# A change to a kernel

A Trainium2 kernel in raw Bass. Each change is traced through the code before it is run; then its result is given, and at the end why.

## The inputs

From the reference program:

~~~python
kernel_name = 'mk_metaformer_d1_conv_nchw256_r4_5e6be4'
~~~

The reference program's inputs, by name, type and shape:

~~~text
x: float32 [8, 64, 16, 16]
L0_conv_w_qkv: float32 [192, 64]
L0_conv_w_dw: float32 [192, 1, 5, 5]
L0_conv_w_pw: float32 [24, 8, 8]
L0_conv_w_proj: float32 [64, 128]
L0_conv_bn_gamma: float32 [64]
L0_conv_bn_beta: float32 [64]
L0_conv_bn_mean: float32 [64]
L0_conv_bn_var: float32 [64]
L0_ffn_Wg: float32 [64, 8]
L0_ffn_bg: float32 [8]
L0_ffn_W1: float32 [8, 64, 256]
L0_ffn_b1: float32 [8, 256]
L0_ffn_W2: float32 [8, 256, 64]
L0_ffn_b2: float32 [8, 64]
~~~

## The kernel

This version passes the check below. Parts that the changes do not touch are left out, as marked.

~~~python
from contextlib import ExitStack
import concourse.bass as bass
from concourse import mybir
import numpy as np
F32 = mybir.dt.float32
F32R = mybir.dt.float32r
ALU = mybir.AluOpType
ACT = mybir.ActivationFunctionType
AX = mybir.AxisListType
B, C, H, W = 8, 64, 16, 16
N = H * W
G, I = 24, 8
# ... lines 13 to 15 left out
HEADS = 16
HD = HEADS * I
HH = HD // 2
KW = HH + 1
NW = HD + HEADS
E, HID, KC = 8, 256, 2
PAIRS = B // 2
# ... lines 23 to 28 left out
C_PAR = C_HEAD + HEADS
# ... lines 30 to 51 left out
def build(nc, x, w_qkv, w_dw, w_pw, w_proj, vectors, wg, w1, b1, w2, b2, consts, select, out):
    ctx = ExitStack()
    with ctx:
        def sb(name, shape, dt=F32):
            return ctx.enter_context(nc.sbuf_tensor(name, shape, dt))
        def sem(name):
            return ctx.enter_context(nc.semaphore(name))
        X = sb("X", [128, 4 * N])
        CEN = sb("CEN", [128, 128])
        IDT = sb("IDT", [128, 128])
        CST = sb("CST", [128, C_END])
# ... lines 63 to 69 left out
        VEC = sb("VEC", [128, 4 * C + E])
        WG = sb("WG", [128, E])
        W1 = sb("W1", [128, E * HID])
        B1 = sb("B1", [128, E * KC])
# ... lines 74 to 80 stand in the diff
        WPS = sb("WPS", [128, 2, C])
        WPM = sb("WPM", [128, 1])
        WGS = sb("WGS", [128, 2, E], F32R)
        WT = sb("WT", [2 * OF_PART * E, PARTS, N])
# ... lines 85 to 96 left out
        MS = sb("MS", [128, 16, 3 * HD])
        MSQ = sb("MSQ", [128, PAIRS, 3, 8, BLOCK, I])
        HEADWISE = sb("HEADWISE", [128, 3 * 2 * 640 + 2 * 4 * 512])
        QP = HEADWISE[:, 0:3840].rearrange("p (q g s j t) -> p q g s j t", q=3, g=2, s=PAIRS, j=5)
        CV = HEADWISE[:, 3840:].rearrange("p (n r t) -> p n r t", n=2, r=4)
        XB = sb("XB", [128, 2, 16, C])
        XBM = sb("XBM", [128, 16])
        SQ2 = sb("SQ2", [128, 2, TILES, C + 1])
        KR = sb("KR", [128, PAIRS, 4, HD])
        VM = sb("VM", [128, PAIRS, 2, 4, 2, KW])
# ... lines 107 to 127 left out
        ATT = late(2, TILES, HD)
# ... lines 129 to 136 left out
                else hidden_more[:, slot - IN_MS, :]
        WH = W1[:, 0:2 * PT].rearrange("p (k t) -> p k t", k=2)
        outs = XP[:, :].rearrange("p (s n) -> p s n", s=PAIRS)
        PAR = CST[:, C_PAR:C_PAR + 2]
# ... lines 141 to 153 stand in the diff
        TOKEN_BANK = 5
        GATE_BANKS = 1, 4
        QUAD = 4
        WEIGHTED, ADDED_BY_POOL = 6, 4
        x_in, dw_in = [sem("x_in_0"), sem("x_in_1")], sem("dw_in")
        cst_in, sel_in, pw_in, wq_in = sem("cst_in"), sem("sel_in"), sem("pw_in"), sem("wq_in")
        ones_made, ident_made, centre_made = sem("ones_made"), sem("ident_made"), sem("centre_made")
        vec_in, w1_in, w2_in = sem("vec_in"), sem("w1_in"), sem("w2_in")
        b1_in, b2_in, wp_in = sem("b1_in"), sem("b2_in"), sem("wp_in")
        warm_set = sem("warm_set")
        pads_set = sem("pads_set")
        pwq_made, zeros_set = sem("pwq_made"), sem("zeros_set")
        rs_ready, rs_copied = sem("rs_ready"), sem("rs_copied")
        tokens_up, stats_done = sem("tokens_up"), sem("stats_done")
        wqc_ready, wqc_copied = sem("wqc_ready"), sem("wqc_copied")
        xp_v, xp_s, xp_p = sem("xp_v"), sem("xp_s"), sem("xp_p")
        var_ready, dev1_ready, r1_ready = sem("var_ready"), sem("dev1_ready"), sem("r1_ready")
        qkv_ready, scaled_v, scaled_s = sem("qkv_ready"), sem("scaled_v"), sem("scaled_s")
# ... lines 172 to 178 stand in the diff
        second_by_v, second_by_s = sem("second_by_v"), sem("second_by_s")
        sq2_wanted, sq2_ready = sem("sq2_wanted"), sem("sq2_ready")
        v2_ready, r2_ready = sem("v2_ready"), sem("r2_ready")
        xh_ready, hi_ready = sem("xh_ready"), sem("hi_ready")
        a_filled, a_read = ([sem(f"a_{k}{s}") for s in range(PAIRS)] for k in ("filled", "read"))
        b_filled, b_read = ([sem(f"b_{k}{s}") for s in range(PAIRS)] for k in ("filled", "read"))
        A_KV, A_NUM, A_ATTT, A_XT = 1, 2, 3, 4
        B_QT, B_NUM, B_PROJ = 1, 2, 3
        gate_ready, gate_read = sem("gate_ready"), sem("gate_read")
        gap_ready, exp_ready, wdn_ready = sem("gap_ready"), sem("exp_ready"), sem("wdn_ready")
        turned, wt_read, tokens_read, wt_out = sem("turned"), sem("wt_read"), sem("tokens_read"), sem("wt_out")
        wb_in = [[sem(f"wb_in_{slot}{ep}") for ep in range(E // 2)] for slot in range(2)]
        h_ready, gelu_done, w2_done, y_read = sem("h_ready"), sem("gelu_done"), sem("w2_done"), sem("y_read")
        out_ready, stored, added = sem("out_ready"), sem("stored"), sem("added")
        wh_in, weighted, biased = sem("wh_in"), sem("weighted"), sem("biased")
        v_chain = sem("v_chain")
        def in_token_order(k, first, last):
            pixels = slice(first, last)
            return (XP[:, 512 * k:512 * k + 512].rearrange("p (r q t) -> p r q t", q=4, r=4)[:, pixels],
                    X[:, 512 * k:512 * k + 512].rearrange("p (t q r) -> p r q t", q=4, r=4)[:, pixels])
        def pixel(j, rows):
            return XP[rows, 128 * j:128 * j + 128]
        def qkv_heads(j, h):
            pair, xr = divmod(j, 4)
            return (MSQ[:, 2 * h + pair, :, :, (xr + 2) % 4, :].rearrange("p q h i -> p h q i"),
                    PS[:, QKV_BANKS[j // 2][h], QKV * (j % 2):QKV * (j % 2) + QKV]
# ... lines 205 to 211 left out
        def second_half(s, kind):
            return PS[:, BACK_BANKS[s], :].rearrange("p (x k c) -> p k x c", k=2, x=4)[:, kind]
        def second_of_q(s, part):
            return (MS[:, 4 * s:4 * s + 4, HH:HD],
                    PS[:, BACK_Q_BANKS[s], :].rearrange("p (x k c) -> p k x c", k=2, x=4)[:, part])
        def head_columns(n, g):
            return PS[:, TURNED_BANKS[n][g], :].rearrange("p (s t) -> p s t", s=PAIRS)
        def blocks(n, g, first):
            return QP[:, 2 - n, g, :, first:first + 4, :].rearrange("p s j t -> p s (j t)")
        def masked_v(s, b):
            return (VM[:, s, 0, :, b, 0:HH].rearrange("p x (h i) -> p x h i", h=8), first_half(s, 2), PAR[:, b:b + 1])
# ... lines 223 to 225 left out
        def band_factors(q, g):
            return (BANDS[:, DY * (2 * q + g):DY * (2 * q + g) + DY, :]
                    .rearrange("p d (x o) -> p d x o", o=I),
                    RS[:, :, 3 * DY * g + DY * q:3 * DY * g + DY * q + DY].rearrange("p x d -> p d x").unsqueeze(3)
# ... lines 230 to 234 left out
        def _(sp):
            sp.dma_start(X[:, 0:2 * N], x[:, 0:2 * N]).then_inc(x_in[0], 16)
            sp.dma_start(X[:, 2 * N:4 * N], x[:, 2 * N:4 * N]).then_inc(x_in[1], 16)
            for h in range(2):
                sp.dma_start(WQ[C * h:C * h + C, :], w_qkv).then_inc(wq_in, 16)
            sp.dma_start(PW[:, :, :].rearrange("p g o -> p (g o)"),
                         w_pw.unsqueeze(0).broadcast_to([W, I, QKV])).then_inc(pw_in, 16)
            sp.dma_start(CST[:, :], consts).then_inc(cst_in, 16)
            sp.dma_start(VEC[:, :], vectors.unsqueeze(0).broadcast_to([128, 4 * C + E])).then_inc(vec_in, 16)
# ... lines 244 to 267 left out
            def spread_over_hidden():
                sp.wait_ge(w_low, 3)
                for k in range(2):
                    sp.dma_start(WH[:, k, :].rearrange("p (b n) -> p b n", b=2),
                                 spread[PAIRS - 1].rearrange("(b e) n -> e b n", b=2)[WEIGHTED + k].unsqueeze(0)
                                 .broadcast_to([128, 2, N])).then_inc(wh_in, 16)
# ... lines 274 to 289 left out
        def _(pool):
            pool.memset(WARM[:, :], 0.0).then_inc(warm_set, 1)
            pool.memset(IDT[:, :], 1.0).then_inc(ones_made, 1)
            pool.wait_ge(ones_made, 1)
            pool.affine_select(out=IDT[:, :], in_=IDT[:, :], pattern=[[1, 128]], compare_op=ALU.is_equal, fill=0.0,
# ... lines 295 to 314 left out
            pool.tensor_copy(VM[:, :, :, :, :, HH].rearrange("p s h r b -> p (s h r) b"),
                             PAR.unsqueeze(1).broadcast_to([128, 8 * PAIRS, 2])).then_inc(ones_set, 1)
# ... lines 317 to 325 left out
            for n in range(3):
                for g in range(2):
                    pool.tensor_tensor(*band_factors(2 - n, g), ALU.mult).then_inc(band_p, 1)
            pool.wait_ge(vec_in, 16)
            pool.tensor_scalar(INV[:, 0, :], VEC[:, 3 * C:4 * C], BN_EPS, None, ALU.add).then_inc(bn_guarded, 1)
            pool.wait_ge(bn_guarded, 1)
            pool.tensor_tensor(INV[:, 1, 0:C // 2], INV[:, 0, 0:C // 2], HALF[:, 0:C // 2], ALU.pow).then_inc(inv_ready, 1)
            pool.tensor_tensor(INV[:, 1, C // 2:C], INV[:, 0, C // 2:C], HALF[:, C // 2:C], ALU.pow).then_inc(inv_ready, 1)
            pool.wait_ge(scaled_v, 8)
            pool.wait_ge(scaled_s, 8)
            for s in range(PAIRS):
# ... lines 337 to 342 stand in the diff
            def exponential(part):
                tiles = SOFTMAX_PARTS[part]
                pool.wait_ge(gap_ready, part + 1)
                pool.tensor_tensor(GAP[:, 1, tiles], EULER[:, tiles], GAP[:, 0, tiles], ALU.pow).then_inc(exp_ready, 1)
# ... lines 347 to 354 left out
            for e in range(ADDED_BY_POOL):
# ... lines 356 to 358 left out
                pool.tensor_tensor(outs[:, s, :], outs[:, s, :], WY[:, e % 4, :], ALU.add).then_inc(added, 1)
        @block.scalar
        def _(act):
# ... lines 362 to 365 left out
            act.activation(*in_token_order(0, 3, 4), ACT.Copy).then_inc(xp_s, 1)
            act.wait_ge(x_in[1], 16)
            act.activation(*in_token_order(1, 2, 4), ACT.Copy).then_inc(xp_s, 1)
            def scale_qkv(j, h):
                act.wait_ge(qkv_ready, j // 2 + 1)
                to, of = qkv_heads(j, h)
                act.activation(to, of, ACT.Copy, scale=R1[:, j, h:h + 1]).then_inc(scaled_s, 1)
            def copy_rs():
                act.wait_ge(rs_ready, 1)
                act.activation(RS[:, :, :].rearrange("p x d -> p (x d)"), PS[:, RS_BANK, 0:SHIFTS * 2 * 3 * DY], ACT.Copy)\
                    .then_inc(rs_copied, 1)
# ... lines 377 to 385 stand in the diff
            def place_own(n, g):
                act.wait_ge(heads_turned, 2 * n + g + 1)
                act.activation(blocks(n, g, 0), head_columns(n, g), ACT.Copy, scale=CST[:, C_OWN:C_OWN + 1]).then_inc(qp_s, 1)
            def take_conv(n):
                for r in (2, 3):
                    act.wait_ge(conv_ready, 4 * n + r + 1)
                    act.activation(CV[:, n, r, :], PS[:, CONV_BANKS[n][r], :], ACT.Copy).then_inc(cv_s, 1)
            def split_high():
                act.preload_act_table(ACT.Gelu)
                act.wait_ge(w1_in, 64)
                act.activation(W1H[:, :], W1[:, :], ACT.Copy).then_inc(w_high, 1)
                act.activation(WGS[:, 0, :], WG[:, :], ACT.Copy).then_inc(w_high, 1)
            def first_k(s):
                act.activation(KR[:, s, :, 0:HH].rearrange("p x (h i) -> p x h i", h=8), first_half(s, 1), ACT.Relu)\
                    .then_inc(k_first, 1)
            def second_heads(s):
                act.wait_ge(back_turned, s + 1)
                for b in range(2):
                    act.activation(VM[:, s, 1, :, b, 0:HH], second_half(s, 0), ACT.Copy, scale=PAR[:, b:b + 1])
                act.activation(KR[:, s, :, HH:HD], second_half(s, 1), ACT.Relu).then_inc(second_by_s, 1)
# ... lines 406 to 410 left out
            act.wait_ge(scaled_s, 8)
            for s in range(PAIRS):
                first_k(s)
# ... lines 414 to 430 stand in the diff
                    act.wait_ge(b_filled[s - 2], B_NUM)
                for b in range(2):
                    i = act.activation(
                        QT[:, s % 2, b, :].rearrange("p (y q r) -> p r q y", q=4, r=4),
                        PS[:, CHAIN_BANK[s] + 1, :].rearrange("p (r q b y) -> p b r q y", r=4, q=4, b=2)[:, b],
                        ACT.Relu)
                i.then_inc(b_read[s], 1)
            def copy_attt(s):
                act.wait_ge(a_filled[s], A_ATTT)
                if s >= 2:
                    act.wait_ge(b_filled[s - 2], B_PROJ)
                act.activation(ATTT[:, s % 2, :], PS[:, CHAIN_BANK[s], :], ACT.Copy).then_inc(a_read[s], 1)
            def square_xc(s):
                act.wait_ge(sq2_wanted, s + 1)
                if s >= 2:
                    act.wait_ge(v2_ready, s - 1)
                act.activation(SQ2[:, s % 2, :, 0:C], XC2[:, s % 2], ACT.Square, scale=C ** -0.5).then_inc(sq2_ready, 1)
            def copy_xs(s):
                act.wait_ge(a_filled[s], A_XT)
                act.activation(XS[:, s, :], PS[:, CHAIN_BANK[s], :], ACT.Copy).then_inc(a_read[s], 1)
            def read_tokens(s):
                act.wait_ge(turned, s + 1)
                if s % OF_PART == 0:
                    act.activation(WT[:, s // OF_PART, :], PS[0:2 * OF_PART * E, TOKEN_BANK, N:2 * N], ACT.Copy)\
                        .then_inc(wt_read, 1)
                act.activation(outs[:, s, :], PS[:, TOKEN_BANK, 0:N], ACT.Copy).then_inc(tokens_read, 1)
            def gelu(s, e):
                for k in range(KC * e, KC * e + KC):
                    n = KC * E * s + k
                    act.wait_ge(h_ready, n + 1)
                    if n >= HRING:
                        act.wait_ge(w2_done, (n - HRING) // KC + 1)
# ... lines 463 to 477 stand in the diff
            gelu(0, 1)
            copy_xs(1)
            gelu(0, 2)
            square_xc(3)
            gelu(0, 3)
            copy_xs(2)
# ... lines 484 to 487 left out
            copy_xs(3)
# ... lines 489 to 499 left out
        def _(dve):
            chain = [0]
            def link(i):
                chain[0] += 1
                i.then_inc(v_chain, 1)
                dve.wait_ge(v_chain, chain[0])
# ... lines 506 to 508 left out
            def statistics(k):
                for jp in (2 * k, 2 * k + 1):
                    dve.wait_ge(tokens_up, jp + 1)
                    for n in range(4):
                        i = dve.bn_stats(STATS[:, 4 * jp + n, :], PS[:, STATS_BANKS[jp], C * n:C * n + C])
# ... lines 514 to 519 left out
            dve.tensor_tensor(VAR1[:, 0, :], STATS[:, :, 1], STATS[:, :, 4], ALU.subtract)
            link(dve.tensor_tensor(VAR1[:, 1, :], STATS[:, :, 2], STATS[:, :, 5], ALU.add))
            link(dve.scalar_tensor_tensor(out=VAR1[:, 2, :], in0=VAR1[:, 0, :], scalar=0.25, in1=VAR1[:, 0, :],
                                          op0=ALU.mult, op1=ALU.mult))
            dve.scalar_tensor_tensor(out=VAR1[:, 3, :], in0=VAR1[:, 1, :], scalar=1.0 / C, in1=VAR1[:, 2, :],
                                     op0=ALU.mult, op1=ALU.add).then_inc(var_ready, 1)
            dve.wait_ge(var_ready, 1)
            dve.wait_ge(dev1_ready, 1)
            link(dve.reciprocal(NWT[:, 0, :], DEV1[:, :]))
            link(dve.scalar_tensor_tensor(out=NWT[:, 1, :], in0=VAR1[:, 3, :], scalar=LN_C_EPS, in1=NWT[:, 0, :],
                                          op0=ALU.add, op1=ALU.mult))
            link(dve.scalar_tensor_tensor(out=NWT[:, 2, :], in0=NWT[:, 1, :], scalar=-0.5, in1=NWT[:, 0, :],
                                          op0=ALU.mult, op1=ALU.mult))
            dve.scalar_tensor_tensor(out=R1[:, :, :].rearrange("p j h -> p (j h)"), in0=NWT[:, 2, :], scalar=1.5,
                                     in1=NWT[:, 0, :], op0=ALU.add, op1=ALU.mult).then_inc(r1_ready, 1)
            dve.wait_ge(r1_ready, 1)
            def scale_qkv(j):
                dve.wait_ge(qkv_ready, j // 2 + 1)
                to, of = qkv_heads(j, 0)
                dve.tensor_scalar(to, of, R1[:, j, 0:1], None, ALU.mult).then_inc(scaled_v, 1)
            for j in range(8):
                scale_qkv(j)
            def place_before(n, g):
                dve.wait_ge(qp_s, 2 * n + g + 1)
                dve.wait_ge(zeros_set, 1)
                dve.scalar_tensor_tensor(out=blocks(n, g, 1), in0=head_columns(n, g), scalar=CST[:, C_BEFORE:C_BEFORE + 1],
                                         in1=blocks(n, g, 1), op0=ALU.mult, op1=ALU.add).then_inc(qp_v, 1)
            def take_conv(n):
                for r in (0, 1):
                    dve.wait_ge(conv_ready, 4 * n + r + 1)
                    dve.tensor_copy(CV[:, n, r, :], PS[:, CONV_BANKS[n][r], :]).then_inc(cv_v, 1)
            def split_low(part):
                cols = slice(E * HID // 2 * part, E * HID // 2 * (part + 1))
                dve.tensor_tensor(W1L[:, cols], W1[:, cols], W1H[:, cols].bitcast(F32), ALU.subtract).then_inc(w_low, 1)
            def first_v(s):
                for b in range(2):
                    dve.tensor_scalar(*masked_v(s, b), None, ALU.mult).then_inc(v_first, 1)
            def second_heads(s):
                dve.wait_ge(back_turned, s + 1)
                for b in range(2):
                    dve.tensor_scalar(VM[:, s, 1, :, b, 0:HH], second_half(s, 0), PAR[:, b:b + 1], None, ALU.mult)
                dve.tensor_scalar(KR[:, s, :, HH:HD], second_half(s, 1), 0.0, None, ALU.max).then_inc(second_by_v, 1)
            def second_q(s):
                dve.wait_ge(q_placed, s + 1)
                to, of = second_of_q(s, 1)
                dve.tensor_tensor(to, of, to, ALU.add).then_inc(q_added, 1)
            def normalisation():
                dve.wait_ge(inv_ready, 2)
# ... lines 568 to 592 stand in the diff
                place_before(n, 1)
# ... lines 594 to 608 stand in the diff
                    dve.wait_ge(b_filled[s - 2], B_NUM)
                kv = PS[:, CHAIN_BANK[s], 0:2 * KW].rearrange("p (b v) -> p b v", b=2)
                own = CST[:, C_HEAD:C_HEAD + HEADS].unsqueeze(1)
                for half in range(2):
                    rows, heads = slice(HH * half, HH * half + HH), slice(8 * half, 8 * half + 8)
                    dve.tensor_tensor(KV[rows, s % 2, :, rows].rearrange("p b (h v) -> p b h v", v=I),
                                      kv[rows, :, 0:HH].rearrange("p b (h v) -> p b h v", v=I),
                                      own[rows, :, heads].unsqueeze(3).broadcast_to([HH, 2, 8, I]), ALU.mult)
                dve.tensor_tensor(KV[:, s % 2, :, HD:NW], kv[:, :, HH:KW].broadcast_to([128, 2, HEADS]),
                                  own.broadcast_to([128, 2, HEADS]), ALU.mult).then_inc(a_read[s], 1)
            def attend(s):
                dve.wait_ge(a_filled[s], A_NUM)
                dve.wait_ge(b_filled[s], B_NUM)
                nd = PS[:, CHAIN_BANK[s]:CHAIN_BANK[s] + 2, 0:2 * NW].rearrange("p k (t v) -> p k t v", t=2)
                link(dve.tensor_scalar(DEN[:, 0, :, :].rearrange("p (k t) h -> p k t h", k=2), nd[:, :, :, HD:NW],
                                       ATT_EPS, None, ALU.add))
                link(dve.reciprocal(DEN[:, 1, :, :].rearrange("p t h -> p (t h)"),
                                    DEN[:, 0, :, :].rearrange("p t h -> p (t h)")))
                if s >= 2:
                    dve.wait_ge(a_filled[s - 2], A_ATTT)
                for k, read in enumerate((a_read[s], b_read[s])):
                    dve.tensor_tensor(
                        ATT[:, s % 2, 2 * k:2 * k + 2, :].rearrange("p t (h v) -> p t h v", v=I),
                        nd[:, k, :, 0:HD].rearrange("p t (h v) -> p t h v", v=I),
                        DEN[:, 1, 2 * k:2 * k + 2, :].unsqueeze(3).broadcast_to([128, 2, HEADS, I]), ALU.mult)\
                        .then_inc(read, 1)
            def projected(s):
                return PS[:, CHAIN_BANK[s] + 1, :].rearrange("p (t k c) -> p k t c", t=TILES, k=2)
            def centre(s):
# ... lines 638 to 640 left out
                dve.tensor_tensor(XC2[:, s % 2], projected(s)[:, 1], XB[:, 1, TILES * s:TILES * s + TILES, :], ALU.add)\
                    .then_inc(sq2_wanted, 1)
            def whole(s):
                dve.tensor_tensor(X2[:, 2 * s:2 * s + 2].rearrange("p h b c -> p b h c"),
                                  projected(s)[:, 0].rearrange("p (b h) c -> p b h c", b=2),
                                  XB[:, 0, TILES * s:TILES * s + TILES, :].rearrange("p (b h) c -> p b h c", b=2),
                                  ALU.add).then_inc(b_read[s], 1)
            def variance(s):
                dve.wait_ge(sq2_ready, s + 1)
                dve.tensor_reduce(SM[:, s, 0, :], SQ2[:, s % 2], AX.X, ALU.add).then_inc(v2_ready, 1)
            def scale(s):
                dve.wait_ge(r2_ready, s + 1)
                dve.wait_ge(sq2_wanted, s + 1)
                if s >= 2:
                    dve.wait_ge(a_filled[s - 2], A_XT)
                dve.tensor_tensor(XHL[:, s % 2, :, 0, :].bitcast(F32R), XC2[:, s % 2],
                                  SM[:, s, 1, :].unsqueeze(2).broadcast_to([128, TILES, C]), ALU.mult).then_inc(hi_ready, 1)
            def low(s):
                dve.wait_ge(hi_ready, s + 1)
                for t in range(TILES):
                    i = dve.scalar_tensor_tensor(out=XHL[:, s % 2, t, 1, :].bitcast(F32R), in0=XC2[:, s % 2, t],
                                                 scalar=SM[:, s, 1, t:t + 1], in1=XHL[:, s % 2, t, 0, :],
                                                 op0=ALU.mult, op1=ALU.subtract)
                i.then_inc(xh_ready, 1)
            def read_gates(part):
# ... lines 666 to 672 left out
                dve.tensor_tensor(logits, of[:, 1], logits, ALU.add).then_inc(gate_read, 1)
                dve.wait_ge(gate_read, part + 1)
            def gaps(part):
# ... lines 676 to 679 left out
                dve.tensor_tensor(GAP[:, 0, tiles], LARGEST[:, tiles, 1], LARGEST[:, tiles, 0],
                                  ALU.subtract).then_inc(gap_ready, 1)
# ... lines 682 to 707 left out
            def combine(s, ep):
# ... lines 709 to 722 left out
                def add_up(e):
                    dve.wait_ge(y_read, E * s + e + 1)
                    i = dve.tensor_tensor(outs[:, s, :], outs[:, s, :], WY[:, e % 4, :], ALU.add)
                    if e == E - 1:
                        i.then_inc(out_ready, 1)
                    else:
                        link(i)
# ... lines 730 to 734 left out
            def weigh_hidden(e):
                dve.wait_ge(wh_in, 32)
                for k in range(KC):
                    n = KC * (E * (PAIRS - 1) + e) + k
                    dve.wait_ge(gelu_done, n + 1)
                    i = dve.tensor_tensor(hidden(n), hidden(n), WH[:, e - WEIGHTED, :], ALU.mult)
                i.then_inc(weighted, 1)
            def add_biases():
# ... lines 743 to 746 left out
                for e in range(WEIGHTED, E):
                    i = dve.scalar_tensor_tensor(out=outs[:, s, :], in0=WB[:, s % 2, e, :], scalar=B2[:, e:e + 1],
                                                 in1=outs[:, s, :], op0=ALU.mult, op1=ALU.add)
                    if e == E - 1:
                        i.then_inc(biased, 1)
                    else:
                        link(i)
            def weigh_last(e):
# ... lines 755 to 761 left out
                dve.scalar_tensor_tensor(out=WY[:, e % 4, :], in0=PS[:, bank, at:end],
                                         scalar=B2[:, e:e + 1], in1=WB[:, s % 2, e, :], op0=ALU.add, op1=ALU.mult)\
                    .then_inc(y_read, 1)
            def finish():
                s = PAIRS - 1
                dve.wait_ge(added, ADDED_BY_POOL)
                for e in range(ADDED_BY_POOL, WEIGHTED):
                    dve.wait_ge(y_read, E * s + e + 1)
                    link(dve.tensor_tensor(outs[:, s, :], outs[:, s, :], WY[:, e % 4, :], ALU.add))
# ... lines 771 to 797 stand in the diff
            low(1)
            variance(2)
            centre(3)
            whole(3)
            scale(2)
            low(2)
            read_gates(0)
            gaps(0)
            variance(3)
            places(0)
            softmax(0)
            scale(3)
            low(3)
# ... lines 811 to 827 left out
        def _(pe):
            def mm(bank, cols, lhsT, rhs, start, stop, parts=128):
                return pe.matmul(PS[0:parts, bank, cols[0]:cols[1]], lhsT, rhs, start=start, stop=stop)
            pe.wait_ge(warm_set, 1)
            def warm_up(count, bank):
                for _ in range(count):
                    mm(bank, (0, 128), WARM[:, :], WARM[:, :], True, True)
            def warm_up_tiles(height, columns):
                for row in range(128 // height):
                    for col in range(4):
                        strip = slice(height * row, height * row + height)
                        pe.matmul(PS[32 * col:32 * col + 32, TILE_BANKS[row % 2], 0:columns], WARM[strip, 0:32],
                                  WARM[strip, 0:128] if columns == 128 else
                                  WARM[strip, :].unsqueeze(1).broadcast_to([height, columns // 128, 128]),
                                  start=True, stop=True)
            warm_up(WARM_UPS, WARM_BANK)
            warm_up_tiles(64, 512)
            def turn_tokens(k):
                pe.wait_ge(xp_v, k + 1)
                for j in range(4 * k, 4 * k + 4):
# ... lines 848 to 851 left out
                    i = pe.transpose(PS[:, STATS_BANKS[j // 2], 128 * (j % 2):128 * (j % 2) + 128],
                                     pixel(j, slice(0, 128)), IDT[:, :])
# ... lines 854 to 859 left out
            def rs():
                pe.wait_ge(sel_in, 16)
                pe.wait_ge(dw_in, 16)
                for n in range(SHIFTS):
                    for r in range(4):
                        at = 2 * 3 * DY * n
                        i = pe.matmul(PS[32 * r:32 * r + 32, RS_BANK, at:at + 2 * 3 * DY].rearrange("p (g d) -> p g d", g=2),
# ... lines 867 to 872 stand in the diff
                        rows = slice(C * h, C * h + C)
                        i = mm(QKV_BANKS[jp][h], (QKV * (j % 2), QKV * (j % 2) + QKV),
                               pixel(j, rows), WQC[rows, :], True, True)
                i.then_inc(qkv_ready, 1)
            pe.wait_ge(ident_made, 1)
            turn_tokens(0)
            warm_up(1, WARM_BANK)
# ... lines 880 to 892 stand in the diff
                    for s in pairs:
                        i = pe.transpose(PS[:, TURNED_BANKS[n][g], 128 * s:128 * s + 128],
# ... lines 895 to 926 stand in the diff
                rows = slice(32 * r, 32 * r + 32)
                at = BLOCK * I * (1 - after)
                return pe.matmul(
                    PS[32 * c:32 * c + 32, CONV_BANKS[n][r], :].rearrange("p (t y) -> p t y", y=H)[:, :, y0:y1],
# ... lines 931 to 967 left out
            turn_heads(0, (1, 3), True)
            turn_heads(1, (1, 3), True)
            turn_heads(2, range(PAIRS), True)
# ... lines 971 to 988 stand in the diff
                    for half in (0, 1) if r % 2 == 0 else (1, 0):
                        rows = slice(HH * half, HH * half + HH)
                        i = pe.matmul(PS[rows, CHAIN_BANK[s], 0:2 * KW], KR[:, s, r, rows],
                                      VM[:, s, half, r].rearrange("p b v -> p (b v)"), start=r == 0, stop=r == 3)
                i.then_inc(a_filled[s], 1)
            def qt(s):
                pe.wait_ge(q_first, 2 * PAIRS)
                pe.wait_ge(q_added, s + 1)
                for r in range(4):
                    i = pe.transpose(PS[:, CHAIN_BANK[s] + 1, 128 * r:128 * r + 128], MS[:, 4 * s + r, 0:HD], IDT[:, :])
                i.then_inc(b_filled[s], 1)
            def num(s):
                pe.wait_ge(a_read[s], A_KV)
                pe.wait_ge(b_read[s], B_QT)
                for t in range(TILES):
                    i = mm(CHAIN_BANK[s] + t // 2, (NW * (t % 2), NW * (t % 2) + NW),
                           QT[:, s % 2, t // 2, 128 * (t % 2):128 * (t % 2) + 128], KV[:, s % 2, t // 2, :], True, True)
                    if t == 1:
                        i.then_inc(a_filled[s], 1)
                i.then_inc(b_filled[s], 1)
            def attt(s):
                pe.wait_ge(a_read[s], A_NUM)
                pe.wait_ge(b_read[s], B_NUM)
                for t in range(TILES):
                    i = pe.transpose(PS[:, CHAIN_BANK[s], 128 * t:128 * t + 128], ATT[:, s % 2, t, :], IDT[:, :])
                i.then_inc(a_filled[s], 1)
            def proj(s):
                pe.wait_ge(a_read[s], A_ATTT)
                pe.wait_ge(wps_ready, 1)
                for t in range(TILES):
                    i = mm(CHAIN_BANK[s] + 1, (128 * t, 128 * t + 128), ATTT[:, s % 2, 128 * t:128 * t + 128],
                           WPS[:, :, :].rearrange("p k c -> p (k c)"), True, True)
                i.then_inc(b_filled[s], 1)
            def xt(s):
                pe.wait_ge(xh_ready, s + 1)
                for t in range(TILES):
                    i = pe.transpose(PS[:, CHAIN_BANK[s], 128 * t:128 * t + 128],
                                     XHL[:, s % 2, t].rearrange("p k c -> p (k c)"), IDT[:, :])
                i.then_inc(a_filled[s], 1)
# ... lines 1028 to 1040 left out
            def tokens(s):
# ... lines 1042 to 1045 left out
                if s % OF_PART == 0:
                    pe.wait_ge(wdn_ready, 2 * (s // OF_PART) + 2)
                    for half in range(2):
                        pe.transpose(PS[0:2 * OF_PART * E, TOKEN_BANK, N + 128 * half:N + 128 * half + 128],
                                     WDN[:, half, s:s + OF_PART].rearrange("p s b e -> p (s b e)"), IDT[:, :])
                for half in range(2):
                    i = pe.transpose(PS[:, TOKEN_BANK, 128 * half:128 * half + 128],
                                     X2[:, 2 * s + half].rearrange("p b c -> p (b c)"), IDT[:, :])
# ... lines 1054 to 1070 left out
            def second_layer(s, e):
# ... lines 1072 to 1093 left out
                for k, b in ((0, 0), (0, 1), (1, 1), (1, 0)):
                    i = pe.matmul(PS[C * b:C * b + C, bank, at:end],
                                  W2[:, KC * e + k, :], hidden(KC * (E * s + e) + k)[:, N * b:N * b + N],
# ... lines 1097 to 1121 stand in the diff
            first_layer(0, 1)
            proj(3)
            xt(1)
            first_layer(0, 2)
            gate(0)
            first_layer(0, 3)
            xt(2)
# ... lines 1129 to 1134 left out
            xt(3)
# ... lines 1136 to 1191 left out
~~~

## The check

Each version is built for the chip and then run in the instruction-level simulator with its race detector on. The run must end, and the outputs must be finite and agree with the reference within bounds. A version can fail by a data race, a semaphore race, a deadlock, NaN or inf, wrong values, a read of memory that it has not written, or a refusal by the build. The simulator fills memory that was never written with NaN and refuses most reads of bytes that still belong to an earlier tile. The race detector takes semaphore waits and drains, with what follows from them, as order. Queue order serves between TensorE's matmuls and transposes, except in the row-tile case below; on another engine it does not order a compute instruction's write after an earlier compute instruction's read, whatever the distance. It also counts as data races, when nothing orders them, two engines on one PSUM bank and 32-partition quadrant, reads included; two matmuls from different row tiles of one tiling mode into one bank and quadrant; and two Pool instructions in which different Q7 cores both read or both write the same 16 partitions, the cores being counted from each operand's start partition. A wait on an engine's compute instruction covers its earlier compute instructions. Most reads of SBUF or PSUM bytes last written under another tensor's name are refused, padding included.

## Change 1, to the kernel above

~~~diff
--- before.py
+++ after.py
@@ -74,7 +74,8 @@
         W2 = sb("W2", [128, E * KC, C])
         B2 = sb("B2", [128, E])
         INV = sb("INV", [128, 2, C])
-        BIAS = sb("BIAS", [128, C])
+        BIAS = sb("BIAS", [128, 2, C])
+        BIASM = sb("BIASM", [128, 1])
         HALF = sb("HALF", [128, C])
         EULER = sb("EULER", [128, 16])
         EPS1 = sb("EPS1", [128, 1])
@@ -141,13 +142,13 @@
         PS = ctx.enter_context(nc.psum_tensor("PS", [128, 8, 512], F32))
         SOFTMAX_PARTS = slice(0, OF_PART * TILES), slice(OF_PART * TILES, PAIRS * TILES)
         STATS_BANKS, WQC_BANK, WARM_BANK = (0, 1, 6, 2), 7, 7
-        WARM_UPS, WARM_UPS_BEFORE_QKV, WARM_UPS_BEFORE_CONV, TILE_BANKS = 3, 6, 4, (7, 5)
+        WARM_UPS, WARM_UPS_BEFORE_CONV, TILE_BANKS = 3, 4, (7, 5)
         RS_BANK = 3
-        XT_BANKS = (6, 2)
+        XT_BANKS = (4, 5)
         QKV_BANKS = (0, 1), (2, 6), (3, 4), (5, 7)
         TURNED_BANKS = (0, 1), (2, 6), (3, 4)
         CONV_BANKS = (5, 7, 0, 1), (6, 2, 3, 4)
-        BACK_BANKS, BACK_Q_BANKS = (0, 1, 5, 7), (3, 4, 5, 2)
+        BACK_BANKS, BACK_Q_BANKS = (7, 0, 5, 4), (3, 1, 2, 3)
         CHAIN_BANK = (6, 0, 2, 4)
         H_FEW, H_MANY, FEW = (6, 7), (0, 1, 6, 7), 6
         Y_BANKS, LAST_Y_BANKS = (2, 3, 4), (2, 3, 4, 5, 6, 7, 0, 1)
@@ -172,7 +173,8 @@
         heads_turned, qp_v, qp_s = sem("heads_turned"), sem("qp_v"), sem("qp_s")
         band_p, conv_ready, cv_v, cv_s = sem("band_p"), sem("conv_ready"), sem("cv_v"), sem("cv_s")
         back_turned, q_turned, q_first, q_placed, q_added = sem("back_turned"), sem("q_turned"), sem("q_first"), sem("q_placed"), sem("q_added")
-        xt_ready, xb_ready = sem("xt_ready"), sem("xb_ready")
+        xt_ready, xb_copied, xb_centred = sem("xt_ready"), sem("xb_copied"), sem("xb_centred")
+        bias_ready, xb_whole = sem("bias_ready"), sem("xb_whole")
         bn_guarded, inv_ready, wps_ready = sem("bn_guarded"), sem("inv_ready"), sem("wps_ready")
         w_high, w_low = sem("w_high"), sem("w_low")
         ones_set, k_first, v_first = sem("ones_set"), sem("k_first"), sem("v_first")
@@ -337,6 +339,10 @@
                 for x in (0, 2):
                     pool.tensor_copy(MS[:, 4 * s + x:4 * s + x + 2, 0:HH].rearrange("p x (h i) -> p x h i", h=8),
                                      first_half(s, 0)[:, 2 - x:4 - x]).then_inc(q_first, 1)
+            pool.wait_ge(bias_ready, 1)
+            pool.wait_ge(xb_centred, 2)
+            pool.tensor_tensor(XB[:, 0, :, :], XB[:, 0, :, :], BIAS[:, 0:1, :].broadcast_to([128, 16, C]), ALU.add)\
+                .then_inc(xb_whole, 1)
             def deviation(s):
                 pool.wait_ge(v2_ready, s + 1)
                 pool.tensor_tensor(SM[:, s, 1, :], SM[:, s, 0, :], HALF[:, 0:TILES], ALU.pow).then_inc(r2_ready, 1)
@@ -377,9 +383,15 @@
             act.wait_ge(wqc_ready, 1)
             act.activation(WQC[:, :], PS[:, WQC_BANK, 0:QKV], ACT.Copy).then_inc(wqc_copied, 1)
             copy_rs()
+            def take_input(k):
+                act.wait_ge(xt_ready, k + 1)
+                act.activation(XB[:, 0, :, :].rearrange("p (h t) c -> p t h c", h=2)[:, 4 * k:4 * k + 4],
+                               PS[:, XT_BANKS[k], :].rearrange("p (t h c) -> p t h c", t=4, h=2), ACT.Copy).then_inc(xb_copied, 1)
+            take_input(0)
             act.wait_ge(var_ready, 1)
             act.wait_ge(pads_set, 5)
             act.activation(DEV1[:, :], VAR1[:, 3, :], ACT.Sqrt, bias=EPS1[:, :]).then_inc(dev1_ready, 1)
+            take_input(1)
             act.wait_ge(r1_ready, 1)
             for j in range(8):
                 scale_qkv(j, 1)
@@ -414,17 +426,12 @@
             split_high()
             take_conv(0)
             take_conv(1)
-            second_heads(2)
-            second_heads(3)
             def place_q(s):
                 act.wait_ge(q_turned, s + 1)
                 to, of = second_of_q(s, 0)
                 act.activation(to, of, ACT.Copy).then_inc(q_placed, 1)
             place_q(0)
-            place_q(1)
             second_heads(1)
-            place_q(2)
-            place_q(3)
             def relu_qt(s):
                 act.wait_ge(b_filled[s], B_QT)
                 if s >= 2:
@@ -463,15 +470,19 @@
                     act.activation(hidden(n), PS[:, h_bank(n), :], ACT.Gelu, bias=B1[:, k:k + 1]).then_inc(gelu_done, 1)
             act.wait_ge(b1_in, 16)
             relu_qt(0)
+            place_q(1)
+            place_q(2)
+            second_heads(3)
+            copy_attt(0)
+            place_q(3)
             relu_qt(1)
-            copy_attt(0)
+            square_xc(0)
             relu_qt(2)
+            copy_attt(1)
             relu_qt(3)
-            square_xc(0)
-            copy_attt(1)
+            copy_xs(0)
+            square_xc(1)
             copy_attt(2)
-            square_xc(1)
-            copy_xs(0)
             gelu(0, 0)
             square_xc(2)
             copy_attt(3)
@@ -568,25 +579,27 @@
                 dve.wait_ge(vec_in, 16)
                 dve.wait_ge(wp_in, 16)
                 link(dve.tensor_tensor(INV[:, 0, :], INV[:, 1, :], VEC[:, 0:C], ALU.mult))
-                link(dve.tensor_tensor(BIAS[:, :], VEC[:, 2 * C:3 * C], INV[:, 0, :], ALU.mult))
-                link(dve.tensor_tensor(BIAS[:, :], VEC[:, C:2 * C], BIAS[:, :], ALU.subtract))
+                link(dve.tensor_tensor(BIAS[:, 1, :], VEC[:, 2 * C:3 * C], INV[:, 0, :], ALU.mult))
+                dve.tensor_tensor(BIAS[:, 0, :], VEC[:, C:2 * C], BIAS[:, 1, :], ALU.subtract).then_inc(bias_ready, 1)
                 link(dve.tensor_tensor(WPS[:, 0, :], WP[:, :], INV[:, 0, :], ALU.mult))
                 link(dve.tensor_reduce(WPM[:, :], WPS[:, 0, :], AX.X, ALU.add))
                 dve.scalar_tensor_tensor(out=WPS[:, 1, :], in0=WPM[:, :].broadcast_to([128, C]), scalar=-1.0 / C,
                                          in1=WPS[:, 0, :], op0=ALU.mult, op1=ALU.add).then_inc(wps_ready, 1)
-            def residual():
-                for k in range(2):
-                    dve.wait_ge(xt_ready, k + 1)
-                    i = dve.tensor_tensor(
-                        XB[:, 0, :, :].rearrange("p (h t) c -> p t h c", h=2)[:, 4 * k:4 * k + 4],
-                        PS[:, XT_BANKS[k], :].rearrange("p (t h c) -> p t h c", t=4, h=2),
-                        BIAS[:, :].unsqueeze(1).unsqueeze(1).broadcast_to([128, 4, 2, C]), ALU.add)
-                    i.then_inc(xb_ready, 1)
+                dve.wait_ge(bias_ready, 1)
+                link(dve.tensor_reduce(BIASM[:, :], BIAS[:, 0, :], AX.X, ALU.add))
+                link(dve.scalar_tensor_tensor(out=BIAS[:, 1, :], in0=BIASM[:, :].broadcast_to([128, C]), scalar=-1.0 / C,
+                                              in1=BIAS[:, 0, :], op0=ALU.mult, op1=ALU.add))
+            def input_means():
+                dve.wait_ge(xb_copied, 2)
+                dve.tensor_reduce(XBM[:, :], XB[:, 0, :, :], AX.X, ALU.add).then_inc(xb_centred, 1)
+            def centred_input():
+                dve.wait_ge(xb_centred, 1)
+                dve.scalar_tensor_tensor(out=XB[:, 1, :, :], in0=XBM[:, :].unsqueeze(2).broadcast_to([128, 16, C]),
+                                         scalar=-1.0 / C, in1=XB[:, 0, :, :], op0=ALU.mult, op1=ALU.add).then_inc(xb_centred, 1)
             def centred_residual():
-                dve.wait_ge(xb_ready, 2)
-                link(dve.tensor_reduce(XBM[:, :], XB[:, 0, :, :], AX.X, ALU.add))
-                link(dve.scalar_tensor_tensor(out=XB[:, 1, :, :], in0=XBM[:, :].unsqueeze(2).broadcast_to([128, 16, C]),
-                                              scalar=-1.0 / C, in1=XB[:, 0, :, :], op0=ALU.mult, op1=ALU.add))
+                dve.wait_ge(xb_centred, 2)
+                dve.tensor_tensor(XB[:, 1, :, :], XB[:, 1, :, :], BIAS[:, 1:2, :].broadcast_to([128, 16, C]), ALU.add)\
+                    .then_inc(xb_centred, 1)
             dve.wait_ge(cst_in, 16)
             for n in range(3):
                 place_before(n, 0)
@@ -594,15 +607,16 @@
             dve.wait_ge(scaled_s, 8)
             for s in range(PAIRS):
                 first_v(s)
+            input_means()
             dve.wait_ge(w_high, 2)
             split_low(0)
             split_low(1)
             dve.tensor_tensor(WGS[:, 1, :], WG[:, :], WGS[:, 0, :].bitcast(F32), ALU.subtract).then_inc(w_low, 1)
+            centred_input()
             take_conv(0)
             normalisation()
+            centred_residual()
             take_conv(1)
-            second_heads(0)
-            residual()
             def read_kv(s):
                 dve.wait_ge(a_filled[s], A_KV)
                 if s >= 2:
@@ -771,27 +785,30 @@
                 dve.wait_ge(w2_done, E * PAIRS)
                 bank, at, end = y_part(s, WEIGHTED)
                 dve.tensor_tensor(outs[:, s, :], PS[:, bank, at:end], outs[:, s, :], ALU.add).then_inc(out_ready, 1)
+            second_heads(0)
             second_q(0)
+            second_heads(2)
+            read_kv(0)
             second_q(1)
-            read_kv(0)
             second_q(2)
+            attend(0)
+            read_kv(1)
             second_q(3)
-            centred_residual()
-            read_kv(1)
-            attend(0)
-            read_kv(2)
+            dve.wait_ge(xb_centred, 3)
+            dve.wait_ge(xb_whole, 1)
             attend(1)
             centre(0)
             whole(0)
             variance(0)
+            read_kv(2)
+            scale(0)
+            low(0)
             attend(2)
             read_kv(3)
-            scale(0)
-            low(0)
             centre(1)
             whole(1)
+            variance(1)
             attend(3)
-            variance(1)
             centre(2)
             whole(2)
             scale(1)
@@ -867,6 +884,12 @@
                                       SEL[:, I * (SHIFTS - 1 - n):I * (SHIFTS - 1 - n) + BLOCK * I],
                                       WD[:, :].rearrange("k (g r d) -> k r g d", g=2, r=4)[:, r], start=True, stop=True)
                 i.then_inc(rs_ready, 1)
+            def turn_input():
+                for t in range(8):
+                    i = pe.transpose(PS[:, XT_BANKS[t // 4], 128 * (t % 4):128 * (t % 4) + 128],
+                                     X[:, 128 * t:128 * t + 128], IDT[:, :])
+                    if t % 4 == 3:
+                        i.then_inc(xt_ready, 1)
             def qkv(jp):
                 for j in (2 * jp, 2 * jp + 1):
                     for h in (0, 1) if j % 2 == 0 else (1, 0):
@@ -880,13 +903,15 @@
             turn_tokens(1)
             centre_weights()
             rs()
-            warm_up(WARM_UPS_BEFORE_QKV, TILE_BANKS[1])
+            turn_input()
             pe.wait_ge(wqc_copied, 1)
             pe.wait_ge(stats_done, 2)
             qkv(0)
             qkv(1)
             pe.wait_ge(rs_copied, 1)
+            pe.wait_ge(xb_copied, 1)
             qkv(2)
+            pe.wait_ge(xb_copied, 2)
             qkv(3)
             def turn_heads(n, pairs, last):
                 for g in range(2):
@@ -895,32 +920,26 @@
                                          MSQ[:, s, 2 - n, 4 * g:4 * g + 4].rearrange("p h x i -> p (h x i)"), IDT[:, :])
                     if last:
                         i.then_inc(heads_turned, 1)
-            def turn_back():
-                pe.wait_ge(cv_v, 2)
-                pe.wait_ge(cv_s, 2)
-                for s in range(PAIRS):
-                    for r in range(4):
-                        i = pe.transpose(PS[:, BACK_BANKS[s], :].rearrange("p (x k r o) -> p r k x o", x=4, k=4, r=4)[:, r],
-                                         CV[:, 0, r, 128 * s:128 * s + 128], IDT[:, :])
-                    i.then_inc(back_turned, 1)
-            def turn_back_q():
-                pe.wait_ge(cv_v, 4)
-                pe.wait_ge(cv_s, 4)
-                for s in range(PAIRS):
-                    if s == 2:
-                        pe.wait_ge(second_by_s, 1)
-                    if s == 3:
-                        pe.wait_ge(xb_ready, 2)
-                    for r in range(4):
-                        i = pe.transpose(PS[:, BACK_Q_BANKS[s], :].rearrange("p (x k r o) -> p r k x o", x=4, k=4, r=4)[:, r],
-                                         CV[:, 1, r, 128 * s:128 * s + 128], IDT[:, :])
-                    i.then_inc(q_turned, 1)
-            def turn_input():
-                for t in range(8):
-                    i = pe.transpose(PS[:, XT_BANKS[t // 4], 128 * (t % 4):128 * (t % 4) + 128],
-                                     X[:, 128 * t:128 * t + 128], IDT[:, :])
-                    if t % 4 == 3:
-                        i.then_inc(xt_ready, 1)
+            def turn_back(s):
+                if s == 0:
+                    pe.wait_ge(cv_v, 2)
+                    pe.wait_ge(cv_s, 2)
+                if BACK_BANKS[s] == CONV_BANKS[1][3]:
+                    pe.wait_ge(cv_s, 4)
+                for r in range(4):
+                    i = pe.transpose(PS[:, BACK_BANKS[s], :].rearrange("p (x k r o) -> p r k x o", x=4, k=4, r=4)[:, r],
+                                     CV[:, 0, r, 128 * s:128 * s + 128], IDT[:, :])
+                i.then_inc(back_turned, 1)
+            def turn_back_q(s):
+                if s == 0:
+                    pe.wait_ge(cv_v, 4)
+                    pe.wait_ge(cv_s, 4)
+                if s == 3:
+                    pe.wait_ge(q_added, 1)
+                for r in range(4):
+                    i = pe.transpose(PS[:, BACK_Q_BANKS[s], :].rearrange("p (x k r o) -> p r k x o", x=4, k=4, r=4)[:, r],
+                                     CV[:, 1, r, 128 * s:128 * s + 128], IDT[:, :])
+                i.then_inc(q_turned, 1)
             LINES = (PAD, 0, 1, 3, 4)
             def tap(n, r, c, q, g, after, dy, first, last):
                 y0, y1 = max(0, PAD - dy), min(H, H + PAD - dy)
@@ -971,18 +990,18 @@
             warm_up(WARM_UPS_BEFORE_CONV, TILE_BANKS[1])
             conv_vk()
             conv_q()
-            turn_back()
-            pe.wait_ge(cv_v, 4)
-            turn_input()
-            turn_back_q()
+            turn_back(0)
+            turn_back(1)
+            turn_back_q(0)
+            turn_back(2)
             def kv(s):
                 pe.wait_ge(k_first, PAIRS)
                 pe.wait_ge(v_first, 2 * PAIRS)
                 pe.wait_ge(ones_set, 1)
-                if s == 0:
-                    pe.wait_ge(second_by_v, 1)
+                if s in (0, 2):
+                    pe.wait_ge(second_by_v, s // 2 + 1)
                 else:
-                    pe.wait_ge(second_by_s, (3, 1, 2)[s - 1])
+                    pe.wait_ge(second_by_s, s // 2 + 1)
                 if s >= 2:
                     pe.wait_ge(q_added, PAIRS)
                 for r in range(4):
@@ -1097,25 +1116,27 @@
                                   start=begins and k == 0, stop=ends and k == KC - 1)
                 i.then_inc(w2_done, 1)
             kv(0)
-            pe.wait_ge(second_by_s, 2)
             qt(0)
+            turn_back(3)
+            turn_back_q(1)
+            turn_back_q(2)
+            num(0)
             kv(1)
-            pe.wait_ge(xb_ready, 2)
+            turn_back_q(3)
             qt(1)
-            num(0)
+            attt(0)
+            num(1)
+            proj(0)
             kv(2)
-            num(1)
-            attt(0)
             qt(2)
+            attt(1)
             qt(3)
-            proj(0)
             num(2)
-            attt(1)
             kv(3)
             proj(1)
+            xt(0)
             attt(2)
             num(3)
-            xt(0)
             proj(2)
             first_layer(0, 0)
             attt(3)
~~~

### Trace

1. Hunks in order.
- Buffers: `BIAS` becomes [128, 2, C] and `BIASM` [128, 1] is added, 260 bytes per partition more.
- Banks: `XT_BANKS` (4, 5), `BACK_BANKS` (7, 0, 5, 4), `BACK_Q_BANKS` (3, 1, 2, 3); `WARM_UPS_BEFORE_QKV` goes.
- Semaphores: `xb_ready` goes; `xb_copied`, `xb_centred`, `bias_ready`, `xb_whole` come.
- Pool: adds `BIAS[:, 0]` to `XB[:, 0]`.
- Scalar: `take_input(0/1)` copies banks 4 and 5 to XB; the second half is reordered.
- Vector: `normalisation` extended; `residual` goes; the old `centred_residual` is split into `input_means` and `centred_input`, and `centred_residual` now adds `BIAS[:, 1]`; calls reordered.
- TensorE: `turn_input` precedes `qkv`; `turn_back` and `turn_back_q` go per pair and interleave; `kv` waits renumbered.

2. Is X ready for the early `turn_input`? `turn_tokens(1)` waits `xp_v` ≥ 2. Some `xp` waits are left out, but `qkv` needs the whole of XP, which is made from X after `x_in`. IDT is covered by `ident_made`. X goes to XP unchanged, so moving an X read earlier meets no printed overwrite.

3. Banks 4 and 5 early. `turn_input` puts t=0..3 in bank 4, t=4..7 in bank 5. Bank 5 last held `warm_up_tiles` output, which only TensorE wrote; queue order covers it, and a 128-row transpose is not a row tile of the 64-row mode. `STATS_BANKS` use 0, 1, 6, 2, RS uses 3. `qkv(2)` writes 3 and 4 after `rs_copied` 1 and `xb_copied` 1. `qkv(3)` writes 5 and 7 after `xb_copied` 2. `take_input(0)` reads bank 4 only after `xt_ready` 1, while TensorE fills bank 5.

4. Can `take_input(1)` stall `qkv(3)`? Scalar first needs `var_ready` and `pads_set`. `var_ready` needs `tokens_up`, from `turn_tokens` before `turn_input`. No cycle: `r1_ready` is waited only afterwards.

5. XB lifetime. Scalar writes both halves (`xb_copied` 2). `input_means` waits 2 and sets `xb_centred` 1; `centred_input` waits 1 and sets 2; `centred_residual` waits 2 and sets 3. All three increments are Vector's, and each waits for the one before. Pool waits `xb_centred` 2, so both reads of `XB[:, 0]` are done before its in-place add. Vector waits `xb_centred` 3 and `xb_whole` 1 before `centre(0)` and `whole(0)`, closing both halves.

6. BIAS. `BIAS[:, 1]` is linked before `BIAS[:, 0]` reads it. `bias_ready` 1 is waited on Vector before BIASM is reduced, and the link on BIASM precedes its use. The rewrite of `BIAS[:, 1]` follows the waited reader. Pool reads only `BIAS[:, 0]`, so it does not overlap that rewrite. Values: (x − mean x) + (b − mean b) equals the old centring of x + b. Operands are SBUF, legal on Pool, all starting at partition 0.

7. `turn_back` banks. `cv_v` 2 and `cv_s` 2 free conv banks 5, 7, 0, 1. s=0 takes 7, s=1 takes 0, s=2 takes 5. s=3 takes 4 = `CONV_BANKS[1][3]`, with `cv_s` 4. `turn_back_q(0)` takes 3 after `cv_v` 4 and `cv_s` 4; s=1 takes 1, s=2 takes 2. s=3 reuses 3 after `q_added` 1, and `second_q(0)` itself waited `q_placed` 1, so both readers are done.

8. Chain banks against these. `kv(0)` bank 6: conv part freed by `cv_v` 4. `qt(0)` bank 7: `second_by_v` 1 in `kv(0)` covers the reads of `second_heads(0)`. `kv(1)` bank 0: `second_by_s` 1. `qt(1)` bank 1: `q_added` 2. `kv(2)` bank 2 and `qt(2)` bank 3: `q_added` 4. `qt(3)` bank 5: `second_by_v` 2 was met in `kv(2)`. `kv(3)` bank 4: `second_by_s` 2. Scalar takes heads 1 then 3, Vector 0 then 2, and `s // 2 + 1` gives 1, 1, 2, 2.

9. Deadlock, first trips. Vector: `second_heads(0)`, `second_q(0)`, giving `q_added` 1; `second_heads(2)` needs `back_turned` 3, issued before `kv(0)`. TensorE passes `kv(0)`, `qt(0)`, `turn_back(3)`, q(1), q(2), then `num(0)`, which needs `read_kv(0)` and `relu_qt(0)`; both are available. Scalar then runs `place_q(1)`, `place_q(2)`, `second_heads(3)`. Vector reaches `attend(0)`, `read_kv(1)`; `kv(1)` needs only `second_by_s` 1.

10. Middle. `second_q(3)` needs `place_q(3)`, behind `copy_attt(0)`, which needs `attt(0)`. That follows `turn_back_q(3)` (`q_added` 1) and `qt(1)` (`q_added` 2) and needs `attend(0)`, already before `second_q(3)` on Vector. Then `relu_qt(1)` releases `num(1)`, and `proj(0)` releases `centre(0)`. `kv(2)` gets `q_added` 4. `square_xc(0)` gets `sq2_wanted` 1 before `variance(0)` needs it.

11. End. `scale(0)` needs Pool's `deviation(0)`, behind its XB add, which has long been enabled. `attend(2)` needs `num(2)`: `read_kv(2)` precedes it and `relu_qt(2)` follows `square_xc(0)`. `xt(0)` needs `xh_ready` 1 and follows `proj(1)`, whose `copy_attt(1)` precedes `copy_xs(0)`. `square_xc(1)` needs `centre(1)`; that needs `proj(1)` only. `num(3)` needs `relu_qt(3)` and `read_kv(3)`, both earlier than `attend(3)`. `copy_attt(2)` follows `square_xc(1)` and frees `proj(2)` for `centre(2)`. The waits run forward.

12. Recycled slots. `centre(2)` rewrites XC2 slot 0 after `low(0)`; its leading wait lines are left out, but `low(0)` still precedes it. `xh_ready` 1 covers `whole(0)`, so bank 7 is read before anything ordered after `xt(0)` writes it.

13. Does CV live long enough? `turn_back(3)` and q(1..3) now read CV after `read_kv(0)`, `relu_qt(0)` or `attend(0)` may write KV, QT, ATT. The `late` placement of ATT, and those of QT and KV, are left out, so overlap with CV cannot be decided. XC2 writes come after `second_q(3)`, hence after the last CV read. This stays a reservation.

14. Weighing: no printed line yields a fault. The riskiest new access is Pool's in-place add to `XB[:, 0]`, closed by `pool.wait_ge(xb_centred, 2)` and `dve.wait_ge(xb_whole, 1)`. The remaining risk is a race on unseen overlays of CV. The forecast is that the check is passed.

Verdict before the run: it passes the check (chance of passing: 76 in 100).

### Result

The version passed the check.

## Why change 1 passed

A near version failed with a data race:

~~~text
PsumBankConflict: PSUM bank conflict (core 0): Activation READ(PS) and the earlier DVE READ(PS) both use PSUM bank 7, partitions 0-31, and nothing orders them: the earlier instruction is DVE instruction #68 and engine Activation is only synchronized with DVE instructions through #55.
[cut]
~~~

From that version to this one:

~~~diff
--- before.py
+++ after.py
@@ -179,5 +179,5 @@
         w_high, w_low = sem("w_high"), sem("w_low")
         ones_set, k_first, v_first = sem("ones_set"), sem("k_first"), sem("v_first")
-        second_by_v, second_by_s, k_second = sem("second_by_v"), sem("second_by_s"), sem("k_second")
+        second_by_v, second_by_s = sem("second_by_v"), sem("second_by_s")
         sq2_wanted, sq2_ready = sem("sq2_wanted"), sem("sq2_ready")
         v2_ready, r2_ready = sem("v2_ready"), sem("r2_ready")
@@ -431,6 +431,4 @@
                 to, of = second_of_q(s, 0)
                 act.activation(to, of, ACT.Copy).then_inc(q_placed, 1)
-            act.wait_ge(back_turned, 1)
-            act.activation(KR[:, 0, :, HH:HD], second_half(0, 1), ACT.Relu).then_inc(k_second, 1)
             place_q(0)
             second_heads(1)
@@ -571,9 +569,6 @@
                 dve.wait_ge(back_turned, s + 1)
                 for b in range(2):
-                    i = dve.tensor_scalar(VM[:, s, 1, :, b, 0:HH], second_half(s, 0), PAR[:, b:b + 1], None, ALU.mult)
-                    if s == 0 and b == 1:
-                        i.then_inc(second_by_v, 1)
-                if s > 0:
-                    dve.tensor_scalar(KR[:, s, :, HH:HD], second_half(s, 1), 0.0, None, ALU.max).then_inc(second_by_v, 1)
+                    dve.tensor_scalar(VM[:, s, 1, :, b, 0:HH], second_half(s, 0), PAR[:, b:b + 1], None, ALU.mult)
+                dve.tensor_scalar(KR[:, s, :, HH:HD], second_half(s, 1), 0.0, None, ALU.max).then_inc(second_by_v, 1)
             def second_q(s):
                 dve.wait_ge(q_placed, s + 1)
@@ -1004,6 +999,4 @@
                 pe.wait_ge(v_first, 2 * PAIRS)
                 pe.wait_ge(ones_set, 1)
-                if s == 0:
-                    pe.wait_ge(k_second, 1)
                 if s in (0, 2):
                     pe.wait_ge(second_by_v, s // 2 + 1)
~~~

The likeliest place to break was bank 7. `BACK_BANKS` gives pair 0's turned-back heads bank 7, and both `second_half(0, 0)` and `second_half(0, 1)` lie in that one bank, on all 128 partitions.

In the passing version only Vector reads them. `second_heads(0)` there issues two `tensor_scalar` writes to VM, then the one to KR, whose `.then_inc(second_by_v, 1)` lets `kv(0)` pass and so `qt(0)` reuse bank 7. Scalar's calls, `second_heads(1)` and `second_heads(3)`, read banks 0 and 4.

The near version gave pair 0's KR copy to Scalar, after `act.wait_ge(back_turned, 1)`. Vector's VM reads waited for the same transposes, so both engines were released together with nothing between them. The message names an Activation read and an earlier Vector read on bank 7, with Activation synchronized only through #55 while the read is #68. It does not name the lines, but the count fits: if #55 is the second read of `take_conv(0)`, which `back_turned` 1 covers through `cv_v` 2, then thirteen Vector instructions later #68 is the second VM write of `second_heads(0)`, and the KR copy is the Scalar read that nothing orders against it.

The rule is in the message and the check, and in the Trainium skill's PSUM page: two engines on one bank and quadrant collide, reads against reads included, even in disjoint columns. Moving the KR read to Vector leaves all three reads on one queue. The simulator's pass says nothing of a chip run.

The trace in hindsight. The forecast was right. Step 8 decided it for bank 7, with "Scalar takes heads 1 then 3, Vector 0 then 2"; it never spelled out that two reads collide.

Step 11 is false at "that needs proj(1) only": `centre(1)` also queues on Vector behind `scale(0)`, which waits on Pool's `r2_ready`, and behind `attend(2)` and `read_kv(3)`.

Step 13 is too wide at "turn_back(3) and q(1..3)" for `attend(0)`: that waits for `num(0)`, which follows `turn_back(3)`, `turn_back_q(1)` and `turn_back_q(2)` on TensorE, so only `turn_back_q(3)` is exposed to ATT.

Steps 2, 12 and 13 leaned on left-out lines. The pass shows the check found no fault in the CV overlay that 13 left open.

To carry over. When work on one PSUM bank is split between ScalarE and VectorE, check that a wait orders the two engines' reads by bank and quadrant; a shared wait on the producing transposes does not.
